# A change to a kernel

A Trainium2 kernel in Tile for eight cores. Each change is traced through the code before it is run; then its result is given, and at the end why.

## The inputs

From the reference program:

~~~python
kernel_name = 'mk_sandwich_d1_jaxref_r8_1c8e9f'
_drawn_inputs = setup_float32
def setup_float32(seed: int=0):
    np.random.seed(seed)
    _w = jnp.asarray
    def _L0_attn_setup():
        import jax, jax.numpy as jnp
        import numpy as np
        import math
        D_MODEL = 256
        N_HEADS = 16
        D_HEAD = 128
        BATCH = 2
        SEQ = 256
        key = jax.random.key(0)
        ks = jax.random.split(key, 5)
        std = 0.02
        x = jax.random.normal(ks[0], (BATCH, SEQ, D_MODEL), dtype=jnp.float32)
        W_Q = std * jax.random.normal(ks[1], (N_HEADS, D_HEAD, D_MODEL), dtype=jnp.float32)
        W_K = std * jax.random.normal(ks[2], (N_HEADS, D_HEAD, D_MODEL), dtype=jnp.float32)
        W_V = std * jax.random.normal(ks[3], (N_HEADS, D_HEAD, D_MODEL), dtype=jnp.float32)
        W_O = std * jax.random.normal(ks[4], (N_HEADS, D_MODEL, D_HEAD), dtype=jnp.float32)
        return {'x': x, 'W_Q': W_Q, 'W_K': W_K, 'W_V': W_V, 'W_O': W_O}
    _L0_attn_in = _L0_attn_setup()
    def _L0_ffn_setup():
        import jax, jax.numpy as jnp
        import numpy as np
        TOP_K = 8
        key = jax.random.key(0)
        k1, k2, k3 = jax.random.split(key, 3)
        B, S, H, E = (4, 512, 256, 64)
        hidden_states = jax.random.normal(k1, (B, S, H), dtype=jnp.float32)
        router_weight = jax.random.normal(k2, (E, H), dtype=jnp.float32)
        router_bias = jnp.zeros((E,), dtype=jnp.float32)
        expert_bias = jax.random.normal(k3, (E, H), dtype=jnp.float32) * 0.1
        return {'hidden_states': hidden_states, 'router_weight': router_weight, 'router_bias': router_bias, 'expert_bias': expert_bias}
    _L0_ffn_in = _L0_ffn_setup()
    _d = {'L0_attn_x': _L0_attn_in['x'], 'L0_attn_W_Q': _L0_attn_in['W_Q'], 'L0_attn_W_K': _L0_attn_in['W_K'], 'L0_attn_W_V': _L0_attn_in['W_V'], 'L0_attn_W_O': _L0_attn_in['W_O'], 'L0_ffn_router_weight': _L0_ffn_in['router_weight'], 'L0_ffn_router_bias': _L0_ffn_in['router_bias'], 'L0_ffn_expert_bias': _L0_ffn_in['expert_bias']}
    _x0 = _d['L0_attn_x']
    _d['L0_attn_x'] = jax.random.normal(jax.random.fold_in(jax.random.key(0), 1), (4, 256, 256), dtype=_x0.dtype)
    del _x0
    return _d
def setup_float32(seed=0):
    import zlib
    import numpy as np
    out = dict(_drawn_inputs(seed))
    spreads = {'L0_ffn_router_bias': (0.0, 0.1)}
    factors = {}
    for name, (base, spread) in spreads.items():
        noise = np.random.default_rng([zlib.crc32(name.encode()), seed]).standard_normal(out[name].shape)
        drawn = base * np.exp(spread * noise) if base else spread * noise
        out[name] = jnp.asarray(drawn.astype(out[name].dtype))
    for name, factor in factors.items():
        out[name] = (out[name] * factor).astype(out[name].dtype)
    return out
def setup_inputs():
    return {k: jnp.asarray(v).astype(jnp.bfloat16) for k, v in setup_float32(0).items()}
~~~

## The kernel

This version passes the check below.

~~~python
import math
import concourse.bass as bass
from concourse import mybir
from concourse.bass import Dst, RemoteDMATransfer
from concourse.kernels.custom_comms.operand import get_peer_info
from concourse.libnrt import ArmIdentity
from concourse.masks import make_identity
FP32 = mybir.dt.float32
BF16 = mybir.dt.bfloat16
ACT = mybir.ActivationFunctionType
ALU = mybir.AluOpType
AX = mybir.AxisListType
EPS = 1e-5
N_ARMS = 128
def input_shard_spec():
    return {
        "L0_attn_x": ("core_a", None, None),
        "L0_attn_W_Q": (("core_b", "hbm"), None, None),
        "L0_attn_W_K": (("core_b", "hbm"), None, None),
        "L0_attn_W_V": (("core_b", "hbm"), None, None),
        "L0_attn_W_O": (("core_b", "hbm"), None, None),
    }
def peers_of(arm):
    base = arm.logical - arm.logical % 8
    by_logical = {}
    for k in range(N_ARMS):
        a = ArmIdentity(k, n=N_ARMS)
        by_logical[a.logical] = a
    return [get_peer_info(arm.pa, by_logical[base + r].pa) for r in range(8)]
def split_mask(masks, per):
    free = 0xFFFF
    out = [0] * len(masks)
    for i in sorted(range(len(masks)), key=lambda i: bin(masks[i]).count("1")):
        got = 0
        for e in range(16):
            if got < per and (free & masks[i]) >> e & 1:
                out[i] |= 1 << e
                free &= ~(1 << e)
                got += 1
        assert got == per
    return out
ORDER = (
    "bn0.D bn1.D ag0.D ag1.D rs0.A ap0.D ap1.D w.34 Tx0.P.01 Tx1.P Ex01.D Ex00.A w.4 qk3.P.2 "
    "bn2.D bn3.D qk1.P.3 Eqk3.A ag2.D ag3.D qk2.P.4 Eqk1.D rs1.A v0.P.5 Eqk2.A ap2.D ka0.P.6 "
    "S1.P.1 ap3.D Ev0.A Tx2.P.02 S2.P.3 M10.D Tx3.P S3.P.4 Ek0.A M20.D v1.P.5 X10.A Ex11.D "
    "M30.D qa0.P.6 X20.A moe.D X30.A Eq0.D mae.D Ev1.A M11.D w.5 S0.P.2 cee.G M21.D X11.A "
    "Ex10.D M00.D X21.A w.5 v3.P.6 R1.D M31.D N11.G X00.A mox.D qk5.P.1 Ev3.A N10.D max.D "
    "M01.D v2.P.5 X31.A cex.G R2.D Eqk5.D qk4.P.3 Ev2.A R3.D qk7.P.0 N20.D X01.A N30.D mow.D "
    "N21.G S5.P.4 Eqk4.A N31.D qk6.P.6 R0.D M50.D Eqk7.A N00.D S4.P.2 M51.D N01.G C3.P.1 "
    "X50.A C2.P.5 M40.D S7.P.3 E3.D Eqk6.A Txo.P.0 M41.D C1.P.4 V3.P.1 X51.A E2.D C0.P.6 E1.D "
    "S6.P.2 Z3.A V2.P.5 E0.D X40.A V1.P.4 R5.D M60.D V0.P.1 N51.D Z1.A Z2.D Z0.A M61.D X41.A "
    "w.4 O0.P.6 Exo.D O1.P X60.A R4.D O2.P M70.D N41.G O3.P N40.D X61.A M71.D g00.D X70.A "
    "R6.D N50.D g01.A N61.D w.6 C4.P.4 X71.A N60.D C5.P.5 sn0.G R70.D E4.D C6.P.1 E5.A N70.D "
    "R71.D w.1 V4.P.2 maw.D E6.A C70.P.0 N71.D cew.G V5.P.3 Z4.D E70.A C71.P.6 V6.P.4 Z5.A "
    "E71.D O4.P.51 Z6.D V70.P.0 O5.P Z70.A V71.P.2 O6.P Z71.A O70.P Twr.P.3 g10.A O71.P Ewr.A "
    "sn10.G g11.A w.2 raw.P.6 sn11.G Eraw.A "
)
def kernel(tc, ins, outs):
    nc = tc.nc
    x, out = ins["L0_attn_x"], outs[0]
    wq, wk, wv, wo = (ins["L0_attn_W_" + n] for n in "QKVO")
    wr, rb, eb = ins["L0_ffn_router_weight"], ins["L0_ffn_router_bias"], ins["L0_ffn_expert_bias"]
    H, T, scale = 4, 4, 1.0 / math.sqrt(128.0)
    E_ = mybir.EngineType
    with (
        tc.sbuf_pool(name="cst", bufs=1) as cst,
        tc.sbuf_pool(name="wrk", bufs=8) as wrk,
        tc.sbuf_pool(name="sml", bufs=8) as sml,
        tc.psum_pool(name="ps", bufs=2) as ps,
        tc.manual_schedule(engines={E_.PE, E_.Activation, E_.DVE, E_.Pool, E_.SP}),
    ):
        xr = cst.tile([128, T, 256], BF16, name="xr")
        xf = x.rearrange("b s d -> (b s) d")
        xl = xf.rearrange("(t p) d -> p t d", p=128)
        qT, kT, vT = (cst.tile([128, 2, 512], BF16, name=n) for n in ("qT", "kT", "vT"))
        oT = cst.tile([128, 1, 1024], BF16, name="oT")
        wr_sb = cst.tile([64, 256], BF16, name="wr_sb")
        eb_sb = cst.tile([64, 256], BF16, name="eb_sb")
        rb_sb = cst.tile([128, 64], BF16, name="rb_sb")
        xo = cst.tile([128, 256], BF16, name="xo")
        nc.sync.dma_start(out=xr[:, 0], in_=xl[:, 0])
        nc.scalar.dma_start(out=xr[:, 1], in_=xl[:, 1])
        nc.scalar.preload_act_table_set("natural_log_exp_and_others")
        nc.sync.dma_start_transpose(out=qT[:], in_=wq.rearrange("h e d -> (h e) d"))
        nc.sync.dma_start_transpose(out=kT[:], in_=wk.rearrange("h e d -> (h e) d"))
        nc.sync.dma_start(out=xr[:, 2:4], in_=xl[:, 2:4])
        nc.sync.dma_start_transpose(out=vT[:], in_=wv.rearrange("h e d -> (h e) d"))
        nc.sync.dma_start_transpose(out=oT[:], in_=wo.rearrange("h d e -> (h d) e"))
        nc.sync.dma_start(out=wr_sb[:], in_=wr[:, :])
        nc.sync.dma_start(out=eb_sb[:], in_=eb[:, :])
        nc.sync.dma_start(out=rb_sb[:], in_=rb[:].unsqueeze(0).to_broadcast([128, 64]))
        pid = nc.sync.partition_id()
        xv = xf.rearrange("(t q r) d -> q t r d", q=4, r=32)
        nc.sync.dma_start(
            out=xo[:], in_=xv[bass.ds(pid % 4, 1)].rearrange("q t r d -> (q t) r d"))
        epst = cst.tile([128, 1], FP32, name="epst")
        nc.vector.memset(epst[:], EPS)
        ident = cst.tile([128, 128], BF16, name="ident")
        make_identity(nc, ident[:])
        mask = cst.tile([128, 256], FP32, name="mask")
        nc.gpsimd.memset(mask[:], 0.0)
        nc.gpsimd.affine_select(
            out=mask[:, 128:256], in_=mask[:, 128:256], compare_op=ALU.is_ge, fill=-1e9,
            base=0, pattern=[[-1, 128]], channel_multiplier=1)
        identf = cst.tile([128, 128], FP32, name="identf")
        nc.gpsimd.tensor_copy(identf[:], ident[:])
        recv = cst.tile([128, 4, 256], BF16, name="recv")
        fin = [cst.tile([128, 4, 256], BF16, name="fin%d" % a) for a in range(2)]
        for a in range(2):
            nc.gpsimd.memset(fin[a][:], 0.0)
        with tc.collective(
            replica_groups=[list(range(8))], shared_outs=[recv[:], fin[0][:], fin[1][:]], sems=4
        ) as cc:
            sem_b = [cc.sems[0], cc.sems[1]]
            sem_f = [cc.sems[2], cc.sems[3]]
            def bank(k, dt=FP32):
                return ps.tile(
                    [128, 512 if dt == FP32 else 1024], dt, name="bank%d" % k, tag="bank%d" % k, bufs=1)
            def copy(eng, dst, src):
                (nc.scalar.copy if eng == "A" else nc.vector.tensor_copy)(dst, src)
            def moments(src, rows, name):
                s6 = sml.tile([rows, 6], FP32, name="s6" + name)
                nc.vector.bn_stats(s6[:], src)
                m2 = cst.tile([rows, 2], FP32, name="m2" + name)
                nc.vector.bn_aggr(m2[:], s6[:])
                return m2
            xn = cst.tile([128, T, 256], BF16, name="xn")
            xT = [cst.tile([128, 2, 256], BF16, name="xT%d" % b) for b in range(2)]
            mv = [cst.tile([128, 2, 2], FP32, name="mv%d" % b) for b in range(2)]
            rstd = [cst.tile([128, 2], FP32, name="rstd%d" % b) for b in range(2)]
            stage = [[cst.tile([128, 256], BF16, name="stage%d%d" % (b, t)) for t in range(2)]
                     for b in range(2)]
            wrc = cst.tile([64, 256], FP32, name="wrc")
            ebc = cst.tile([64, 256], BF16, name="ebc")
            xoc = cst.tile([128, 256], FP32, name="xoc")
            wrT = cst.tile([128, 2, 64], FP32, name="wrT")
            xoT = cst.tile([128, 2, 128], FP32, name="xoT")
            raw_xo = cst.tile([128, 64], FP32, name="raw_xo")
            vxe = cst.tile([128, 1], FP32, name="vxe")
            U = 2 * H
            B = {}
            W = {}
            ops = {}
            def op(name):
                def reg(f):
                    ops[name] = f
                    return f
                return reg
            def evac(dst, src):
                return lambda e: copy(e, dst() if callable(dst) else dst, src())
            def ln(b):
                s6 = {}
                for t in range(2):
                    i = 2 * b + t
                    @op("bn%d" % i)
                    def _(e, i=i):
                        s6[i] = sml.tile([128, 6], FP32, name="st")
                        nc.vector.bn_stats(s6[i][:], xr[:, i])
                    @op("ag%d" % i)
                    def _(e, i=i, t=t):
                        nc.vector.bn_aggr(mv[b][:, t], s6[i][:])
                    @op("ap%d" % i)
                    def _(e, i=i, t=t):
                        nc.vector.tensor_scalar(
                            xn[:, i], xr[:, i], mv[b][:, t, 0:1], rstd[b][:, t:t + 1],
                            op0=ALU.subtract, op1=ALU.mult)
                    @op("Tx%d" % i)
                    def _(e, *banks, i=i, t=t):
                        if t == 0:
                            B["x%d" % b] = [bank(k, BF16) for k in banks]
                        for c in range(2):
                            nc.tensor.transpose(
                                B["x%d" % b][c][:, t * 128:(t + 1) * 128],
                                xn[:, i, c * 128:(c + 1) * 128], ident[:])
                @op("rs%d" % b)
                def _(e):
                    lnv = sml.tile([128, 2], FP32, name="lnv")
                    nc.scalar.activation(lnv[:], mv[b][:, :, 1], ACT.Ln, bias=epst[:])
                    nc.scalar.activation(rstd[b][:], lnv[:], ACT.Exp, scale=-0.5)
                for c in range(2):
                    ops["Ex%d%d" % (b, c)] = evac(xT[b][:, c], lambda c=c: B["x%d" % b][c][:, 0:256])
            def attention(u):
                b, h = divmod(u, H)
                q = wrk.tile([128, 2, 256], BF16, name="qk")
                P = [wrk.tile([128, 128 * (i + 1)], BF16, name="P%d" % i) for i in range(2)]
                N = [wrk.tile([128, 128 * (i + 1)], BF16, name="N%d" % i) for i in range(2)]
                S = [wrk.tile([128, 128 * (i + 1)], FP32, name="S%d" % i) for i in range(2)]
                nm = [sml.tile([128, 1], FP32, name="nm%d" % i) for i in range(2)]
                sm = sml.tile([128, 2], FP32, name="sm")
                rs = sml.tile([128, 2], FP32, name="rs")
                PT = wrk.tile([128, 384], BF16, name="PT")
                z = wrk.tile([128, 256], BF16, name="z")
                def project(p, n):
                    for c in range(2):
                        nc.tensor.matmul(
                            p, (qT, kT)[n][:, c, h * 128:(h + 1) * 128], xT[b][:, c],
                            start=c == 0, stop=c == 1)
                @op("qk%d" % u)
                def _(e, k):
                    p = B["qk%d" % u] = bank(k)
                    for n in range(2):
                        project(p[:, n * 256:(n + 1) * 256], n)
                ops["Eqk%d" % u] = evac(q.rearrange("p n s -> p (n s)"), lambda: B["qk%d" % u][:])
                for n in range(2):
                    @op("%sa%d" % ("qk"[n], u))
                    def _(e, k, n=n):
                        p = B["%s%d" % ("qk"[n], u)] = bank(k)
                        project(p[:, 0:256], n)
                    ops["E%s%d" % ("qk"[n], u)] = evac(
                        q[:, n], lambda n=n: B["%s%d" % ("qk"[n], u)][:, 0:256])
                @op("S%d" % u)
                def _(e, k):
                    p = B["S%d" % u] = bank(k)
                    nc.tensor.matmul(
                        p[:, 0:128], q[:, 0, 0:128], q[:, 1, 0:128], start=True, stop=True)
                    nc.tensor.matmul(p[:, 128:384], q[:, 0, 128:256], q[:, 1], start=True, stop=True)
                def softmax(i, n):
                    @op("M%d%d" % (u, i))
                    def _(e):
                        nc.vector.tensor_tensor_reduce(
                            S[i][:], B["S%d" % u][:, i * 128:i * 128 + n], mask[:, 256 - n:256],
                            -scale, 3e38, op0=ALU.add, op1=ALU.min, accum_out=nm[i][:])
                    @op("X%d%d" % (u, i))
                    def _(e):
                        nc.scalar.activation(
                            P[i][:], S[i][:], ACT.Exp, bias=nm[i][:], scale=-1.0,
                            accum_out=sm[:, i:i + 1])
                    @op("R%d%d" % (u, i))
                    def _(e):
                        nc.vector.reciprocal(rs[:, i:i + 1], sm[:, i:i + 1])
                    @op("N%d%d" % (u, i))
                    def _(e):
                        (nc.gpsimd if e == "G" else nc.vector).tensor_scalar(
                            N[i][:], P[i][:], rs[:, i:i + 1], None, op0=ALU.mult)
                softmax(0, 128)
                softmax(1, 256)
                @op("R%d" % u)
                def _(e):
                    nc.vector.reciprocal(rs[:], sm[:])
                blocks = [N[0][:], N[1][:, 0:128], N[1][:, 128:256]]
                def to_T(key, lo, hi):
                    def f(e, k):
                        p = B[key] = bank(k, BF16)
                        for i in range(lo, hi):
                            nc.tensor.transpose(
                                p[:, (i - lo) * 128:(i - lo + 1) * 128], blocks[i], ident[:])
                    ops["C" + key] = f
                    ops["E" + key] = evac(
                        PT[:, lo * 128:hi * 128], lambda: B[key][:, 0:(hi - lo) * 128])
                to_T("%d" % u, 0, 3)
                to_T("%d0" % u, 0, 1)
                to_T("%d1" % u, 1, 3)
                def v(t):
                    return W["v%d" % (2 * b + t)][:, h * 128:(h + 1) * 128]
                @op("V%d" % u)
                def _(e, k):
                    p = B["V%d" % u] = bank(k)
                    nc.tensor.matmul(p[:, 0:256], v(0), PT[:, 0:256], start=True, stop=False)
                    nc.tensor.matmul(p[:, 128:256], v(1), PT[:, 256:384], start=False, stop=True)
                ops["Z%d" % u] = evac(z[:], lambda: B["V%d" % u][:, 0:256])
                for t in range(2):
                    @op("V%d%d" % (u, t))
                    def _(e, k, t=t):
                        p = B["V%d%d" % (u, t)] = bank(k)[:, 0:128]
                        for j in range(t + 1):
                            nc.tensor.matmul(
                                p, v(j), PT[:, (t + j) * 128:(t + j + 1) * 128],
                                start=j == 0, stop=j == t)
                    ops["Z%d%d" % (u, t)] = evac(
                        z[:, t * 128:(t + 1) * 128], lambda t=t: B["V%d%d" % (u, t)])
                def out_proj(t):
                    nc.tensor.matmul(
                        B["o%d" % b][t], z[:, t * 128:(t + 1) * 128],
                        oT[:, 0, h * 256:(h + 1) * 256],
                        start=h == 0 and (b == 1 or t == 0), stop=h == H - 1,
                        skip_group_check=True)
                @op("O%d" % u)
                def _(e, *banks):
                    if banks:
                        p = [bank(k) for k in banks]
                        B["o%d" % b] = [p[0][:, 0:256], p[1][:, 0:256] if b else p[0][:, 256:512]]
                    for t in range(2):
                        out_proj(t)
                for t in range(2):
                    ops["O%d%d" % (u, t)] = lambda e, t=t: out_proj(t)
            for b in range(2):
                ln(b)
            for u in range(U):
                attention(u)
            for t in range(4):
                W["v%d" % t] = wrk.tile([128, 512], BF16, name="v")
                @op("v%d" % t)
                def _(e, k, t=t):
                    p = B["v%d" % t] = bank(k)
                    for c in range(2):
                        nc.tensor.matmul(
                            p[:], xT[t // 2][:, c, t % 2 * 128:(t % 2 + 1) * 128], vT[:, c],
                            start=c == 0, stop=c == 1)
                ops["Ev%d" % t] = evac(W["v%d" % t][:], lambda t=t: B["v%d" % t][:])
            def send(b, tiles):
                per = 2 if len(tiles) == 2 else 4
                for arm in tc.SwitchCoreId([E_.Pool], n=N_ARMS):
                    pe = peers_of(arm)
                    rank = arm.logical % 8
                    g, hg = rank // 4 * 4, rank % 4
                    masks = split_mask([pe[g + r].peer_dma_mask for r in range(4) for _ in tiles], per)
                    cc.remote_dma_fused([
                        RemoteDMATransfer(
                            dma_engine_mask=masks[r * len(tiles) + j],
                            src=stage[b][t][32 * r:32 * r + 32],
                            dst=Dst(recv[32 * (2 * b + t):32 * (2 * b + t) + 32, hg],
                                    rid=pe[g + r].peer_routing_id,
                                    pnc=pe[g + r].peer_pid, write_sem=sem_b[b].sem))
                        for r in range(4) for j, t in enumerate(tiles)])
            for b in range(2):
                for t in range(2):
                    ops["g%d%d" % (b, t)] = evac(stage[b][t][:], lambda b=b, t=t: B["o%d" % b][t])
            ops["sn0"] = lambda e: send(0, [0, 1])
            ops["sn10"] = lambda e: send(1, [0])
            ops["sn11"] = lambda e: send(1, [1])
            M2 = {}
            def centre(key, dst, src, rows):
                s6 = {}
                @op("mo" + key)
                def _(e):
                    s6[0] = sml.tile([rows, 6], FP32, name="s6" + key)
                    nc.vector.bn_stats(s6[0][:], src[:])
                @op("ma" + key)
                def _(e):
                    M2[key] = cst.tile([rows, 2], FP32, name="m2" + key)
                    nc.vector.bn_aggr(M2[key][:], s6[0][:])
                @op("ce" + key)
                def _(e):
                    nc.gpsimd.tensor_scalar(dst[:], src[:], M2[key][:, 0:1], None, op0=ALU.subtract)
                    if key == "x":
                        nc.gpsimd.tensor_scalar(
                            vxe[:], M2["x"][:, 1:2], 1.0 + EPS, None, op0=ALU.add)
            centre("w", wrc, wr_sb, 64)
            centre("x", xoc, xo, 128)
            centre("e", ebc, eb_sb, 64)
            @op("Twr")
            def _(e, k):
                p = B["wr"] = bank(k)
                for c in range(2):
                    nc.tensor.transpose(
                        p[:, c * 64:(c + 1) * 64], wrc[:, c * 128:(c + 1) * 128], identf[0:64, 0:64])
            ops["Ewr"] = evac(wrT.rearrange("p c e -> p (c e)"), lambda: B["wr"][:, 0:128])
            @op("Txo")
            def _(e, k):
                p = B["xo"] = bank(k, BF16)
                for c in range(2):
                    nc.tensor.transpose(
                        p[:, c * 128:(c + 1) * 128], xo[:, c * 128:(c + 1) * 128], ident[:])
            ops["Exo"] = evac(xoT.rearrange("p c e -> p (c e)"), lambda: B["xo"][:, 0:256])
            @op("raw")
            def _(e, k):
                p = B["raw"] = bank(k)
                for c in range(2):
                    nc.tensor.matmul(
                        p[:, 0:64], xoT[:, c], wrT[:, c], start=c == 0, stop=c == 1)
            ops["Eraw"] = evac(raw_xo[:], lambda: B["raw"][:, 0:64])
            warm = bank(7)[:, 0:128]
            def warm_up(n):
                for _ in range(n):
                    nc.tensor.matmul(warm, ident[:], ident[:], start=True, stop=True)
            for token in ORDER.split():
                name, eng, *banks = token.split(".")
                if name == "w":
                    warm_up(int(eng))
                else:
                    ops[name](eng, *[int(k) for k in "".join(banks)])
            mxo = M2["x"]
            warm_up(14)
            for b in range(2):
                cc.wait_inc(sem_b[b], 16 + 16 * b, acquire=[recv[:]])
            pa = bank(0)[:, 0:256]
            for r in range(4):
                nc.tensor.matmul(pa, ident[:], recv[:, r], start=r == 0, stop=r == 3)
            paT = [bank(1 + c)[:, 0:128] for c in range(2)]
            for c in range(2):
                for r in range(4):
                    nc.tensor.matmul(
                        paT[c], recv[:, r, c * 128:(c + 1) * 128], ident[:],
                        start=r == 0, stop=r == 3)
            def tiny(name):
                return sml.tile([128, 1], FP32, name=name)
            def rsqrt(v, name, bias, scale=1.0):
                l1 = tiny("l" + name)
                nc.scalar.activation(l1[:], v, ACT.Ln, bias=bias, scale=scale)
                r1 = tiny("r" + name)
                nc.scalar.activation(r1[:], l1[:], ACT.Exp, scale=-0.5)
                return r1
            ma = moments(pa, 128, "a")
            paTs = cst.tile([128, 256], FP32, name="paTs")
            for c in range(2):
                nc.scalar.copy(paTs[:, c * 128:(c + 1) * 128], paT[c])
            r = rsqrt(ma[:, 1:2], "a", epst[:])
            junk = cst.tile([128, 256], FP32, name="junk")
            cov2 = tiny("cov2")
            nc.vector.tensor_tensor_reduce(
                junk[:], pa, xoc[:], 2.0 / 256, 0.0, op0=ALU.mult, op1=ALU.add, accum_out=cov2[:])
            A = cst.tile([128, 256], FP32, name="A")
            v1 = tiny("v1")
            nc.vector.scalar_tensor_tensor(
                v1[:], r[:], -EPS, cov2[:], op0=ALU.mult, op1=ALU.add)
            nc.vector.scalar_tensor_tensor(
                A[:], pa, r[:], xo[:], op0=ALU.mult, op1=ALU.add)
            r1 = rsqrt(v1[:], "b", vxe[:], r[:])
            raw = bank(3)
            for c in range(2):
                nc.tensor.matmul(
                    raw[:, 0:64], paTs[:, c * 128:(c + 1) * 128], wrT[:, c],
                    start=c == 0, stop=c == 1)
            warm_up(24)
            L1 = cst.tile([128, 64], FP32, name="L1")
            nc.vector.scalar_tensor_tensor(
                L1[:], raw[:, 0:64], r[:], raw_xo[:], op0=ALU.mult, op1=ALU.add)
            L = cst.tile([128, 64], FP32, name="L")
            nc.vector.scalar_tensor_tensor(
                L[:], L1[:], r1[:], rb_sb[:], op0=ALU.mult, op1=ALU.add)
            nmx = tiny("nmx")
            nc.vector.tensor_reduce(nmx[:], L[:], axis=AX.X, op=ALU.max, negate=True)
            top = cst.tile([128, 8], FP32, name="top")
            nc.vector.max(top[:], L[:])
            e = cst.tile([128, 64], FP32, name="e")
            Z = tiny("Z")
            nc.scalar.activation(e[:], L[:], ACT.Exp, bias=nmx[:], accum_out=Z[:])
            c1 = tiny("c1")
            nc.vector.tensor_scalar(
                c1[:], ma[:, 0:1], r[:], mxo[:, 0:1], op0=ALU.mult, op1=ALU.add)
            Xn = cst.tile([128, 256], BF16, name="Xn")
            nc.scalar.activation(Xn[:], A[:], ACT.Identity, bias=c1[:], scale=-1.0)
            R = cst.tile([128, 64], FP32, name="R")
            nc.vector.match_replace(R[:], top[:], L[:], -3e38)
            em = cst.tile([128, 64], BF16, name="em")
            sw = tiny("sw")
            nc.vector.scalar_tensor_tensor(
                em[:], R[:], -2.9e38, e[:], op0=ALU.is_le, op1=ALU.mult, accum_out=sw[:])
            sn = tiny("sn")
            nc.vector.tensor_scalar(sn[:], sw[:], r1[:], -1.0, op0=ALU.mult, op1=ALU.mult)
            dg = cst.tile([128, 128], BF16, name="dg")
            nc.vector.tensor_scalar(dg[:], ident[:], sn[:], None, op0=ALU.mult)
            pwT = bank(4, BF16)[0:64, 0:128]
            nc.tensor.transpose(pwT, em[:], ident[:])
            emT = cst.tile([64, 128], BF16, name="emT")
            nc.scalar.copy(emT[:], pwT)
            pf = bank(5)[:, 0:256]
            nc.tensor.matmul(pf, dg[:], Xn[:], start=True, stop=False)
            nc.tensor.matmul(pf, emT[:], ebc[:], start=False, stop=True)
            z2 = tiny("z2")
            nc.vector.tensor_scalar(z2[:], Z[:], Z[:], EPS, op0=ALU.mult, op1=ALU.mult)
            mr = tiny("mr")
            nc.vector.tensor_mul(mr[:], ma[:, 0:1], r[:])
            B = cst.tile([128, 256], FP32, name="B")
            nc.vector.tensor_scalar(B[:], A[:], mr[:], None, op0=ALU.subtract)
            ss = tiny("ss")
            sq = cst.tile([128, 256], FP32, name="sq")
            nc.scalar.activation(sq[:], pf, ACT.Square, accum_out=ss[:])
            rf = rsqrt(ss[:], "f", z2[:], 1.0 / 256)
            y = cst.tile([128, 256], BF16, name="y")
            nc.vector.scalar_tensor_tensor(
                y[:], pf, rf[:], B[:], op0=ALU.mult, op1=ALU.add)
            for arm in tc.SwitchCoreId([E_.Pool], n=N_ARMS):
                pe = peers_of(arm)
                rank = arm.logical % 8
                a, hg = rank // 4, rank % 4
                per = 4 if a == 0 else 2
                masks = split_mask([pe[0].peer_dma_mask] * 4, per)
                cc.remote_dma_fused([
                    RemoteDMATransfer(
                        dma_engine_mask=masks[t],
                        src=y[32 * t:32 * t + 32],
                        dst=Dst(fin[a][32 * hg:32 * hg + 32, t],
                                rid=pe[0].peer_routing_id, pnc=pe[0].peer_pid,
                                write_sem=sem_f[a].sem))
                    for t in range(4)])
                if rank == 0:
                    cc.wait_inc(sem_f[0], 4 * 16, acquire=[fin[0][:]])
                    cc.wait_inc(sem_f[1], 4 * 8, acquire=[fin[1][:]])
            ov = out.rearrange("b s d -> (b s) d").rearrange("(a n p) d -> a p n d", a=2, p=128)
            nc.sync.dma_start(out=ov[0], in_=fin[0][:])
            nc.sync.dma_start(out=ov[1], in_=fin[1][:])
~~~

## The check

Each version is built for the chip and then run in the instruction-level simulator with its race detector on. The run must end, and the outputs must be finite and agree with the reference within bounds. A version can fail by a data race, a semaphore race, a deadlock, NaN or inf, wrong values, a read of memory that it has not written, or a refusal by the build. The simulator fills memory that was never written with NaN and refuses most reads of bytes that still belong to an earlier tile. Tile gives a tile its slot at its first write; tiles of one tag take their slots in the order in which the code first writes them, while other ready work may be reordered; a deadlock over slots is found when the kernel is built.

## Change 1, to the kernel above

~~~diff
--- before.py
+++ after.py
@@ -40,20 +40,20 @@
         assert got == per
     return out
 ORDER = (
-    "bn0.D bn1.D ag0.D ag1.D rs0.A ap0.D ap1.D w.34 Tx0.P.01 Tx1.P Ex01.D Ex00.A w.4 qk3.P.2 "
-    "bn2.D bn3.D qk1.P.3 Eqk3.A ag2.D ag3.D qk2.P.4 Eqk1.D rs1.A v0.P.5 Eqk2.A ap2.D ka0.P.6 "
-    "S1.P.1 ap3.D Ev0.A Tx2.P.02 S2.P.3 M10.D Tx3.P S3.P.4 Ek0.A M20.D v1.P.5 X10.A Ex11.D "
-    "M30.D qa0.P.6 X20.A moe.D X30.A Eq0.D mae.D Ev1.A M11.D w.5 S0.P.2 cee.G M21.D X11.A "
-    "Ex10.D M00.D X21.A w.5 v3.P.6 R1.D M31.D N11.G X00.A mox.D qk5.P.1 Ev3.A N10.D max.D "
-    "M01.D v2.P.5 X31.A cex.G R2.D Eqk5.D qk4.P.3 Ev2.A R3.D qk7.P.0 N20.D X01.A N30.D mow.D "
-    "N21.G S5.P.4 Eqk4.A N31.D qk6.P.6 R0.D M50.D Eqk7.A N00.D S4.P.2 M51.D N01.G C3.P.1 "
-    "X50.A C2.P.5 M40.D S7.P.3 E3.D Eqk6.A Txo.P.0 M41.D C1.P.4 V3.P.1 X51.A E2.D C0.P.6 E1.D "
-    "S6.P.2 Z3.A V2.P.5 E0.D X40.A V1.P.4 R5.D M60.D V0.P.1 N51.D Z1.A Z2.D Z0.A M61.D X41.A "
-    "w.4 O0.P.6 Exo.D O1.P X60.A R4.D O2.P M70.D N41.G O3.P N40.D X61.A M71.D g00.D X70.A "
-    "R6.D N50.D g01.A N61.D w.6 C4.P.4 X71.A N60.D C5.P.5 sn0.G R70.D E4.D C6.P.1 E5.A N70.D "
-    "R71.D w.1 V4.P.2 maw.D E6.A C70.P.0 N71.D cew.G V5.P.3 Z4.D E70.A C71.P.6 V6.P.4 Z5.A "
-    "E71.D O4.P.51 Z6.D V70.P.0 O5.P Z70.A V71.P.2 O6.P Z71.A O70.P Twr.P.3 g10.A O71.P Ewr.A "
-    "sn10.G g11.A w.2 raw.P.6 sn11.G Eraw.A "
+    "bn0.D ag0.D bn1.D ag1.D rs0.A ap0.D ap1.D w.34 Tx0.P.01 Tx1.P Ex00.D Ex01.A bn2.D w.4 "
+    "qk1.P.2 bn3.D ka0.P.3 Eqk1.A qa0.P.4 ag2.D ag3.D Ek0.D qk3.P.5 rs1.A Eq0.D S1.P.6 v1.P.0 "
+    "Eqk3.A M10.D ap2.G ap3.D S0.P.1 X10.A v0.P.2 M11.D Ev1.A M00.D S3.P.3 qk2.P.4 Ev0.D "
+    "X00.A Tx2.P.56 Tx3.P M01.D Eqk2.A Ex11.D X01.A Ex10.D w.4 S2.P.0 mow.D qk6.P.2 X11.A "
+    "M20.D R0.D M30.D qk4.P.1 X20.A N01.G N00.D M21.D X30.A Txo.P.4 M31.D v2.P.6 X21.A R1.D "
+    "Eqk4.D C0.P.5 N11.G X31.A qk5.P.0 R2.D N10.D Eqk6.A S4.P.3 E0.D N21.G v3.P.1 R3.D mox.D "
+    "Eqk5.A M40.D V0.P.5 N20.G Ev2.A max.D C1.P.2 Exo.D S5.P.0 N30.G Z0.A E1.D w.1 C2.P.4 "
+    "X40.A M50.D N31.G S6.P.6 M41.D V1.P.5 X50.A O0.P.2 M60.D qk7.P.3 E2.D X41.A cex.G Z1.D "
+    "X60.A C3.P.4 M51.D O1.P Eqk7.A R4.D E3.D V2.P.5 M61.D N40.G X51.A w.1 V3.P.0 Z2.D S7.P.4 "
+    "N41.G Ev3.A Z3.D w.2 O2.P R5.D X61.A M70.D O3.P N51.G N50.D C4.P.3 M71.D X70.A R6.D E4.D "
+    "g00.A N60.G w.3 C5.P.6 N61.D X71.A V4.P.5 g01.D C6.P.0 R70.D E5.A maw.D R71.D sn0.G "
+    "N70.D E6.A N71.D w.2 V5.P.1 Z4.D C70.P.4 cew.G C71.P.3 Z5.D V6.P.2 E70.A O4.P.60 E71.A "
+    "Z6.D V70.P.5 O5.P Z70.A V71.P.4 O6.P cee.G Z71.A O70.P Twr.P.1 g10.A O71.P sn10.G Ewr.D "
+    "g11.A w.3 raw.P.3 sn11.G Eraw.D "
 )
 def kernel(tc, ins, outs):
     nc = tc.nc
@@ -74,8 +74,7 @@
         xl = xf.rearrange("(t p) d -> p t d", p=128)
         qT, kT, vT = (cst.tile([128, 2, 512], BF16, name=n) for n in ("qT", "kT", "vT"))
         oT = cst.tile([128, 1, 1024], BF16, name="oT")
-        wr_sb = cst.tile([64, 256], BF16, name="wr_sb")
-        eb_sb = cst.tile([64, 256], BF16, name="eb_sb")
+        ew = cst.tile([128, 256], BF16, name="ew")
         rb_sb = cst.tile([128, 64], BF16, name="rb_sb")
         xo = cst.tile([128, 256], BF16, name="xo")
         nc.sync.dma_start(out=xr[:, 0], in_=xl[:, 0])
@@ -86,8 +85,8 @@
         nc.sync.dma_start(out=xr[:, 2:4], in_=xl[:, 2:4])
         nc.sync.dma_start_transpose(out=vT[:], in_=wv.rearrange("h e d -> (h e) d"))
         nc.sync.dma_start_transpose(out=oT[:], in_=wo.rearrange("h d e -> (h d) e"))
-        nc.sync.dma_start(out=wr_sb[:], in_=wr[:, :])
-        nc.sync.dma_start(out=eb_sb[:], in_=eb[:, :])
+        nc.sync.dma_start(out=ew[0:64], in_=eb[:, :])
+        nc.sync.dma_start(out=ew[64:128], in_=wr[:, :])
         nc.sync.dma_start(out=rb_sb[:], in_=rb[:].unsqueeze(0).to_broadcast([128, 64]))
         pid = nc.sync.partition_id()
         xv = xf.rearrange("(t q r) d -> q t r d", q=4, r=32)
@@ -130,7 +129,7 @@
             rstd = [cst.tile([128, 2], FP32, name="rstd%d" % b) for b in range(2)]
             stage = [[cst.tile([128, 256], BF16, name="stage%d%d" % (b, t)) for t in range(2)]
                      for b in range(2)]
-            wrc = cst.tile([64, 256], FP32, name="wrc")
+            ewc = cst.tile([128, 256], FP32, name="ewc")
             ebc = cst.tile([64, 256], BF16, name="ebc")
             xoc = cst.tile([128, 256], FP32, name="xoc")
             wrT = cst.tile([128, 2, 64], FP32, name="wrT")
@@ -161,7 +160,7 @@
                         nc.vector.bn_aggr(mv[b][:, t], s6[i][:])
                     @op("ap%d" % i)
                     def _(e, i=i, t=t):
-                        nc.vector.tensor_scalar(
+                        (nc.gpsimd if e == "G" else nc.vector).tensor_scalar(
                             xn[:, i], xr[:, i], mv[b][:, t, 0:1], rstd[b][:, t:t + 1],
                             op0=ALU.subtract, op1=ALU.mult)
                     @op("Tx%d" % i)
@@ -230,8 +229,12 @@
                         nc.vector.reciprocal(rs[:, i:i + 1], sm[:, i:i + 1])
                     @op("N%d%d" % (u, i))
                     def _(e):
-                        (nc.gpsimd if e == "G" else nc.vector).tensor_scalar(
-                            N[i][:], P[i][:], rs[:, i:i + 1], None, op0=ALU.mult)
+                        if e == "G":
+                            nc.gpsimd.tensor_tensor(
+                                N[i][:], P[i][:], rs[:, i:i + 1].to_broadcast([128, n]), op=ALU.mult)
+                        else:
+                            nc.vector.tensor_scalar(
+                                N[i][:], P[i][:], rs[:, i:i + 1], None, op0=ALU.mult)
                 softmax(0, 128)
                 softmax(1, 256)
                 @op("R%d" % u)
@@ -335,16 +338,19 @@
                     if key == "x":
                         nc.gpsimd.tensor_scalar(
                             vxe[:], M2["x"][:, 1:2], 1.0 + EPS, None, op0=ALU.add)
-            centre("w", wrc, wr_sb, 64)
+            centre("w", ewc, ew, 128)
             centre("x", xoc, xo, 128)
-            centre("e", ebc, eb_sb, 64)
+            @op("cee")
+            def _(e):
+                nc.gpsimd.tensor_copy(ebc[:], ewc[0:64])
             @op("Twr")
             def _(e, k):
                 p = B["wr"] = bank(k)
                 for c in range(2):
                     nc.tensor.transpose(
-                        p[:, c * 64:(c + 1) * 64], wrc[:, c * 128:(c + 1) * 128], identf[0:64, 0:64])
-            ops["Ewr"] = evac(wrT.rearrange("p c e -> p (c e)"), lambda: B["wr"][:, 0:128])
+                        p[:, c * 128:(c + 1) * 128], ewc[:, c * 128:(c + 1) * 128], identf[:])
+            ops["Ewr"] = evac(
+                wrT[:], lambda: B["wr"][:, 0:256].rearrange("p (c e) -> p c e", c=2)[:, :, 64:128])
             @op("Txo")
             def _(e, k):
                 p = B["xo"] = bank(k, BF16)
~~~

### Trace

1. Hunks in order.
 - ORDER is rewritten: new bank digits, new engine letters (`ap2.G`, more `N*.G`, `Ewr.D`, `Eraw.D`), and `moe` and `mae` are gone.
 - `wr_sb` and `eb_sb` become one `ew` [128,256] BF16, with two DMAs: eb into rows 0:64, wr into rows 64:128.
 - `wrc` [64,256] becomes `ewc` [128,256] FP32.
 - `ap` may run on gpsimd.
 - `N` on gpsimd becomes `tensor_tensor` with a broadcast `rs`.
 - `centre("w", ewc, ew, 128)` replaces two centres; `cee` becomes a copy from `ewc[0:64]` to `ebc`.
 - `Twr` makes two [128,128] transposes; `Ewr` takes columns 64:128 of each half.

2. Are all tokens registered, with no needed op dropped? `moe` and `mae` lose both their registration and their tokens, and no read of `M2["e"]` is left. `mow`, `maw`, `cew`, `mox`, `max`, `cex` each appear in that order, and `cee` follows `cew`. The other names (`ka0`, `qa0`, `C70`, `R70`, `O71`, `sn11`) come from the unchanged registrations. `mxo = M2["x"]` exists because `max.D` ran.

3. Bank reuse, first trips. Each bank tag has `bufs=1`, so a tile whose predecessor's last reader comes later in ORDER could deadlock.
 - `Tx0.P.01` takes 0 and 1; `Tx1` reuses the same pair; `Ex00.D` and `Ex01.A` empty both.
 - `qk1` 2, `ka0` 3, `qa0` 4, `qk3` 5, `S1` 6 are all fresh.
 - `v1.P.0` follows `Ex00`, and `S0.P.1` follows `Ex01`. `v0.P.2` follows `Eqk1.A`. `S3.P.3` follows `Ek0.D`, and `qk2.P.4` follows `Eq0.D`.
 - `Tx2.P.56` needs `Eqk3.A` for 5 and both `M10.D`, `M11.D` for 6; all come earlier.

4. Middle trips.
 - `S2.P.0` follows `Ev1.A`; `qk6.P.2` follows `Ev0.D`; `qk4.P.1` follows `M00`, `M01`.
 - `Txo.P.4` follows `Eqk2.A`; `v2.P.6` follows `Ex11.D`; `C0.P.5` follows `Ex10.D`.
 - `qk5.P.0` follows `M20`, `M21`; `S4.P.3` follows `M30`, `M31`; `v3.P.1` follows `Eqk4.D`.
 - `V0.P.5` follows `E0.D`; `C1.P.2` follows `Eqk6.A`; `S5.P.0` follows `Eqk5.A`; `C2.P.4` follows `Exo.D`; `S6.P.6` follows `Ev2.A`.
 - `V1.P.5` follows `Z0.A`; `O0.P.2` follows `E1.D`; `qk7.P.3` follows `M40`, `M41`; `C3.P.4` follows `E2.D`.

5. Last trips.
 - `V2.P.5` follows `Z1.D`; `V3.P.0` follows `M50`, `M51`; `S7.P.4` follows `E3.D`; `C4.P.3` follows `Eqk7.A`.
 - `C5.P.6` follows `M60`, `M61`; `V4.P.5` follows `Z2.D`; `C6.P.0` follows `Z3.D`; `V5.P.1` follows `Ev3.A`.
 - `C70.P.4` follows `M70`, `M71`; `C71.P.3` follows `E4.D`; `V6.P.2` follows `g00.A`, `g01.D`.
 - `O4.P.60` follows `E5.A` (6) and `E6.A` (0). `V70.P.5` follows `Z4.D`, `V71.P.4` follows `E70.A`, `Twr.P.1` follows `Z5.D`, `raw.P.3` follows `E71.A`.
 - In the tail, bank 0 follows `g11.A`, bank 1 `Ewr.D`, bank 2 `Z6.D`, bank 3 `Eraw.D`, bank 4 `Z71.A`, bank 5 `Z70.A`. No slot waits on a later instruction.

6. Is each operand produced before it is read?
 - `R0.D` reads all of `sm`: `X00.A` and `X01.A` precede it. `R1` follows `X10`, `X11`; `R2` follows `X20`, `X21`; `R3` follows `X30`, `X31`; `R4` follows `X40`, `X41`; `R5` follows `X50`, `X51`; `R6` follows `X60`, `X61`. `R70` and `R71` follow `X70` and `X71`.
 - Every `C` follows both of its `N`s: `C0` after `N01.G N00.D`, `C2` after `N21.G`, `N20.G`, `C3` after `N30.G`, `N31.G`, `C5` after `N51.G N50.D`, `C6` after `N60.G`, `N61.D`.
 - `V0` follows `Ev1` and `Ev0`; `V4` follows `Ev2` and `Ev3`. `qk6`, `qk4` follow `Ex10`, `Ex11`. `S4` follows `Eqk4.D`, `S7` follows `Eqk7.A`.
 - `O1`, `O2`, `O3` follow their `Z`s, and `g00.A` follows `O3`. `sn0.G` follows `g01.D`.
 All engine queues therefore agree with one acyclic order.

7. The two output accumulators of batch 0 share bank 2. `start=h == 0 and (b == 1 or t == 0)` gives one start, and t=1's first matmul finds the bits clear. As the Trainium skill's PSUM page puts it, a write without first_mm overwrites where the bit is clear. No other tile takes bank 2 between `O0` and `g01.D`. For batch 1, digits 6 and 0 give two separate banks, so both starts are safe.

8. Do two engines meet in one bank? `Ex00.D` and `Ex01.A` read different banks. `Ex11.D` reads 6 and `Ex10.A`'s successor `Ex10.D` reads 5. `g00.A` and `g01.D` both read bank 2 within one tile, a pair that Tile serializes at bank granularity. `g10.A` reads 6 while `O71` writes 0. No conflict is left unordered.

9. `ap2.G` reads SBUF `xr`, `mv[1]`, `rstd[1]` and writes `xn`; `rs1.A` precedes it, and `Tx2` follows. The new `N` on gpsimd takes `rs[:, i:i + 1].to_broadcast([128, n])`, with `n` 128 or 256 from `softmax(0, 128)` and `softmax(1, 256)`, matching `P[i]`. All operands are SBUF, so the GpSimd ban on PSUM is untouched. Mixed BF16 and FP32 inputs feed an elementwise multiply computed in fp32; the Trainium skill states no rule for mixed input dtypes here. A stride-zero free step is an ordinary later dim.

10. The merged weights. Rows 0:64 come from `in_=eb[:, :]`, rows 64:128 from `in_=wr[:, :]`; all 128 rows are written before `mow.D` reads them. `M2["w"]` is [128,2], so column 0 serves both halves.
 `ewc` is the centred pair in FP32. `cee` copies partitions 0:64 to `ebc` 0:64, so the value is rounded to BF16 once, as before. Could the copy read stale rows on Pool? Input and output partitions coincide, so each core reads what it wrote itself, and Tile tracks the dependency besides.

11. `Twr`: input [128,128] FP32 with `identf[:]`, which is [128,128], and output at columns `c*128` of a 512-column FP32 bank, ending at 256. Row 64+e of `ewc` becomes column 64+e of each half, so `[:, :, 64:128]` yields exactly the router columns, shape [128,2,64], equal to `wrT[:]`. Swapping the halves would feed the bias to the router; the slice agrees with the DMA rows. `Ewr.D` has a single PSUM input and precedes `raw.P.3`.

12. Pools: the eight attention units share 8 slots per tag, so changed first-write order never recycles a live `qk`, `P`, `N` or `sm`. `st` has four users. SBUF growth is small. Remote sends keep their number, their order, and the semaphore totals of 16 and 32.

13. Nothing found breaks. The riskiest new access is the `ewc` slicing, closed by `nc.sync.dma_start(out=ew[64:128], in_=wr[:, :])` with `[:, :, 64:128]`. The residual doubt is the builder's acceptance of the gpsimd `tensor_tensor` with mixed dtypes. The forecast is a pass.

Verdict before the run: it passes the check (chance of passing: 88 in 100).

### Result

The version passed the check.

## Why change 1 passed

A near version read memory that it had not written, or went out of bounds:

~~~text
concourse.bass_interp.WorkerFailure: Worker process crashed during simulation: 1 (exit code 1), 2 (exit code 1), 3 (exit code 1), 4 (exit code 1), 5 (exit code 1), 6 (exit code 1), 7 (exit code 1), 8 (exit code 1)
Worker 1 raised RuntimeError: Attempt to read data for sbuf tensor ewc_163 (id: 32) accessed memory that's uninitialized
(The other workers' errors are in this exception's `raised`, and on stderr.)
~~~

From that version to this one:

~~~diff
--- before.py
+++ after.py
@@ -41,18 +41,18 @@
     return out
 ORDER = (
-    "bn0.D ag0.D bn1.D ag1.D rs0.A ap0.D ap1.D w.34 Tx0.P.01 Tx1.P Ex01.D Ex00.A bn3.D w.4 "
-    "qa0.P.2 ka0.P.3 bn2.D Eq0.A qk3.P.4 ag3.D Ek0.A ag2.D qk1.P.5 rs1.A Eqk3.D S0.P.6 v0.P.1 "
-    "Eqk1.A ap3.G M00.D ap2.D S3.P.0 X00.A qk2.P.2 M01.D Ev0.A M30.D S1.P.3 Tx2.P.45 v1.P.6 "
-    "M31.D X30.A Tx3.P mow.D X01.A Ex10.D maw.D X31.A Ex11.D cee.G R0.D M10.D w.6 qk6.P.1 "
-    "Ev1.A N00.D R3.D M11.D qk4.P.0 Eqk2.A N30.D N01.G N31.D Eqk6.A v2.P.4 mox.D Eqk4.D cew.G "
-    "X10.A S2.P.5 C0.P.6 Ev2.A S6.P.3 max.D M20.D C3.P.2 E0.D v3.P.1 X11.A cex.G M60.D E3.D "
-    "qk7.P.0 X60.A M61.D X20.A R1.D V3.P.4 M21.D qk5.P.6 Ev3.A Eqk7.D N11.G S4.P.2 X21.A "
-    "Twr.P.3 Z3.D N10.G Eqk5.A M40.D Txo.P.5 R2.D S7.P.1 Ewr.D X40.A N20.G C1.P.0 N21.D "
-    "V0.P.4 M41.D Exo.A S5.P.6 Z0.A C2.P.3 E1.D raw.P.5 X41.A M50.D E2.D V1.P.2 M51.D X50.A "
-    "V2.P.4 R4.D O0.P.0 X61.A Z1.D N40.G Z2.D X51.A w.2 O1.P N41.G Eraw.D R6.D O2.P M70.D "
-    "O3.P R5.D N60.D X70.A N61.G N50.D w.1 C4.P.3 N51.D g00.A R70.D M71.D w.1 C5.P.6 E4.A "
-    "N70.D w.1 C6.P.2 g01.A E5.D V4.P.4 X71.A E6.D C70.P.5 sn0.G V5.P.1 E70.D Z4.A V6.P.3 "
-    "R71.D V70.P.0 Z5.A N71.D w.1 O4.P.62 Z6.A Z70.D C71.P.5 O5.P E71.D O6.P O70.P V71.P.4 "
-    "g10.D Z71.A w.3 O71.P sn10.G g11.A sn11.G "
+    "bn0.D ag0.D bn1.D ag1.D rs0.A ap0.D ap1.D w.34 Tx0.P.01 Tx1.P Ex00.D Ex01.A bn2.D w.4 "
+    "qk1.P.2 bn3.D ka0.P.3 Eqk1.A qa0.P.4 ag2.D ag3.D Ek0.D qk3.P.5 rs1.A Eq0.D S1.P.6 v1.P.0 "
+    "Eqk3.A M10.D ap2.G ap3.D S0.P.1 X10.A v0.P.2 M11.D Ev1.A M00.D S3.P.3 qk2.P.4 Ev0.D "
+    "X00.A Tx2.P.56 Tx3.P M01.D Eqk2.A Ex11.D X01.A Ex10.D w.4 S2.P.0 mow.D qk6.P.2 X11.A "
+    "M20.D R0.D M30.D qk4.P.1 X20.A N01.G N00.D M21.D X30.A Txo.P.4 M31.D v2.P.6 X21.A R1.D "
+    "Eqk4.D C0.P.5 N11.G X31.A qk5.P.0 R2.D N10.D Eqk6.A S4.P.3 E0.D N21.G v3.P.1 R3.D mox.D "
+    "Eqk5.A M40.D V0.P.5 N20.G Ev2.A max.D C1.P.2 Exo.D S5.P.0 N30.G Z0.A E1.D w.1 C2.P.4 "
+    "X40.A M50.D N31.G S6.P.6 M41.D V1.P.5 X50.A O0.P.2 M60.D qk7.P.3 E2.D X41.A cex.G Z1.D "
+    "X60.A C3.P.4 M51.D O1.P Eqk7.A R4.D E3.D V2.P.5 M61.D N40.G X51.A w.1 V3.P.0 Z2.D S7.P.4 "
+    "N41.G Ev3.A Z3.D w.2 O2.P R5.D X61.A M70.D O3.P N51.G N50.D C4.P.3 M71.D X70.A R6.D E4.D "
+    "g00.A N60.G w.3 C5.P.6 N61.D X71.A V4.P.5 g01.D C6.P.0 R70.D E5.A maw.D R71.D sn0.G "
+    "N70.D E6.A N71.D w.2 V5.P.1 Z4.D C70.P.4 cew.G C71.P.3 Z5.D V6.P.2 E70.A O4.P.60 E71.A "
+    "Z6.D V70.P.5 O5.P Z70.A V71.P.4 O6.P cee.G Z71.A O70.P Twr.P.1 g10.A O71.P sn10.G Ewr.D "
+    "g11.A w.3 raw.P.3 sn11.G Eraw.D "
 )
 def kernel(tc, ins, outs):
~~~

The place where this could most easily have broken is the new copy `nc.gpsimd.tensor_copy(ebc[:], ewc[0:64])`. Before the change, `cee` centred `eb_sb` itself and needed only its own `mae`. After it, `cee` reads what `cew` writes through `centre("w", ewc, ew, 128)`, so `cew.G` has to come earlier in `ORDER`. The loop `for token in ORDER.split()` calls the ops in the written order, and a read traced before its write has no producer to depend on.

The line that keeps it right is in the new `ORDER`: "N70.D E6.A N71.D w.2 V5.P.1 Z4.D C70.P.4 cew.G C71.P.3", with "O6.P cee.G Z71.A" on the next line. `maw.D` stands earlier still.

The near version differs in `ORDER` alone. It has "maw.D X31.A Ex11.D cee.G R0.D" and, on the following line, "mox.D Eqk4.D cew.G". There `cee` reads `ewc` before anything has written it, and the message says so: `sbuf tensor ewc_163` "accessed memory that's uninitialized". The rule comes from the code and the message.

`Twr.P.1` also reads `ewc`, and it too follows `cew.G`; `ebc` is read only in the tail, after `cee.G`.

The trace in hindsight. The forecast was right. Step 2 decided it with "`cee` follows `cew`"; step 10 added that the copy's partitions coincide. The false steps are small and none bears on the result. Step 2's "each appear in that order" holds within `w` and within `x`, but not over the six tokens: `ORDER` has `max.D` and `cex.G` before `maw.D`. Step 8's "`Ex10.A`'s successor `Ex10.D`" is false: `ORDER` has only `Ex10.D`, and it reads bank 5. Step 12's "SBUF growth is small" is false: a [64, 256] tile reserves its bytes on all 128 partitions, so `ewc` takes what `wrc` took, one `ew` replaces both `wr_sb` and `eb_sb`, and the footprint shrinks. The result settles the doubt of step 13, the gpsimd `tensor_tensor` with mixed dtypes, for the build and simulator; a chip was not run.

To carry over. When a change makes one op read a buffer that another op writes, under a hand-written issue order, find both tokens and check that the writer's comes first.
